# A change to a kernel

A Trainium2 kernel in raw Bass. Each change is traced through the code before it is run; then its result is given, and at the end why.

## The kernel

This version passes the check below. Parts that the changes do not touch are left out, as marked.

~~~python
from contextlib import ExitStack
import numpy as np
import concourse.bass as bass
from concourse import mybir
ALU = mybir.AluOpType
ACT = mybir.ActivationFunctionType
AX = mybir.AxisListType.X
F32 = mybir.dt.float32
BF16 = mybir.dt.bfloat16
F32R = mybir.dt.float32r
U32 = mybir.dt.uint32
P = 128
B, L = 8, 512
J = L // P
NS = 16
E, FF = 8, 512
FT = FF // P
# ... lines 18 to 21 left out
MT = E * I1 // P
# ... lines 23 to 38 left out
    ("before", [P, P]), ("ones", [P, P]), ("steps", [P, T]), ("tiles", [P, NT]),
# ... lines 40 to 46 left out
LAYER0_ONLY = {"before", "ones", "steps", "tiles", "router0"}
# ... lines 48 to 54 left out
def two_layers(nc, x, w, out, xs, ys):
    with ExitStack() as ctx:
        def sb(name, shape, dt=F32):
            return ctx.enter_context(nc.sbuf_tensor(name, shape, dt))
        def sems(names, scope=ctx):
            return [scope.enter_context(nc.semaphore(n)) for n in names.split()]
# ... lines 61 to 67 left out
        bank = [ctx.enter_context(nc.psum_tensor(f"bank{i}", [P, 2, L], F32)) for i in range(4)]
        def bk(i):
            return bank[i // 2][:, i % 2, :]
# ... lines 71 to 83 left out
        scan = scan_tiles(nc, ctx)
        gate2 = sb("gate2", [P, 2, T])
        slot2 = sb("slot2", [P, 2, T], U32)
        bias_cols = nc.dram_tensor("bias_cols", (E, P, 2 * FT), F32, kind="Internal").ap()
# ... lines 88 to 92 left out
        expert_of = only0.enter_context(nc.sbuf_tensor("expert_of", [P, NT], U32))
        token_of = only0.enter_context(nc.sbuf_tensor("token_of", [P, NT], U32))
        bias16 = only0.enter_context(nc.sbuf_tensor("bias16", [3, E * P], BF16))
        bcol = only0.enter_context(nc.sbuf_tensor("bcol", [P, E * XB // P], F32))
        w2 = only0.enter_context(nc.sbuf_tensor("w2", [P, E * FF], F32))
        ones16 = only0.enter_context(nc.sbuf_tensor("ones16", [3, P], BF16))
        xn_t_all = only0.enter_context(nc.sbuf_tensor("xn_t_all", [P, B * L], F32))
# ... lines 100 to 109 left out
        with ExitStack() as own:
# ... lines 111 to 117 left out
            with nc.Block() as block:
                @block.sync
                def _(sp):
# ... lines 121 to 126 left out
                    sp.dma_start(b2[:, :], biases.rearrange("(e k) -> e k", e=E)[:, 2 * FF:].rearrange("e (k c) -> e k c", c=E)).then_inc(setup_in, 16)
                    sp.wait_ge(setup_bias, 5)
                    for part in range(3):
                        sp.dma_start(bias16[part:part + 1, :], bias_part[:, part, :]).then_inc(setup_rows, 16)
                    sp.wait_ge(setup_done, 1)
                    sp.dma_start(bias_cols.rearrange("e p c -> p e c"),
                                 bcol[:, :].rearrange("p (e k) -> p e k", e=E)[:, :, 0:2 * FT]).then_inc(setup_rows, 16)
# ... lines 134 to 151 left out
                    nc.vector.tensor_copy(ident16[:], c["ident"][:])
# ... lines 153 to 189 left out
                def _(pe):
# ... lines 191 to 199 left out
                    nc.tensor.transpose(bk(4)[:, 0:E * XB // P], bias_rows[:, :], c["ident"][0:E * XB // P, 0:E * XB // P]).then_inc(setup_mm, 1)
# ... lines 201 to 219 left out
def scan_tiles(nc, ctx):
    def sb(name, shape, dt=F32):
        return ctx.enter_context(nc.sbuf_tensor("sc_" + name, shape, dt))
# ... lines 223 to 229 left out
class Scan:
# ... lines 231 to 233 left out
    def project(self, what, to, xn_t):
        s, c = self.s, self.c
        weight, rows, sem = {"dt": (c["wdt"][:], P, "sc_dtp"), "bc": (c["wbc"][:, 0:2 * NS], 2 * NS, "sc_bcp"),
                             "x": (c["wx"][:], P, "sc_xp"), "z": (c["wz"][:], P, "sc_zp")}[what]
        self.nc.tensor.matmul(to[0:rows, :], weight, xn_t, start=True, stop=True).then_inc(s[sem], 1)
    def project_out(self, pe, b, to):
        pe.wait_ge(self.s["sc_yz"], b + 1)
        for j in range(J):
            last = self.nc.tensor.matmul(to[:, j * P:(j + 1) * P], self.v["y"][:, 0, j * P:(j + 1) * P], self.c["wout"][:],
                                         start=True, stop=True)
        last.then_inc(self.s["sc_outp"], 1)
    def store_bc(self, sp, b):
        sp.wait_ge(self.s["sc_bc"], b + 1)
        sp.dma_start(self.bc_d[b], self.v["bc32"][:, :]).then_inc(self.s["sc_bc_out"], 16)
    def load_rows(self, eng, b, k, what):
        n = b * NC + k
        if k == 0:
            eng.wait_ge(self.s["sc_bc_out"], 16 * (b + 1))
        if n >= 2:
            eng.wait_ge(self.s["sc_ub" if what == 0 else "sc_hc"], n - 1)
        first = NS * what + PER * k
        eng.dma_start(self.v["bc_wide"][:, n % 2, what, :, :],
                      self.bc_d[b, first:first + PER, :].partition_broadcast(P)).then_inc(self.rows_in[what][n % 2], 16)
    def take_bc(self, act, b, at):
        act.wait_ge(self.s["sc_bcp"], b + 1)
        if b >= 1:
            act.wait_ge(self.s["sc_bc_out"], 16 * b)
        self.nc.scalar.activation(self.v["bc32"][:], at[0:2 * NS, :], ACT.Identity,
                                  bias=self.c["bbc"][0:2 * NS, :]).then_inc(self.s["sc_bc"], 1)
    def take_dt(self, act, b, at):
        af, v, s, c = self.nc.scalar.activation, self.v, self.s, self.c
        act.wait_ge(s["sc_dtp"], b + 1)
        if b >= 1:
            act.wait_ge(s["sc_dt"], b)
        af(v["log_dt"][:], at, ACT.Abs, bias=c["bdt"][:])
        af(v["relu_dt"][:], at, ACT.Relu, bias=c["bdt"][:]).then_inc(s["sc_dtr"], 1)
        act.wait_ge(s["sc_dtr"], b + 1)
        af(v["log_dt"][:], v["log_dt"][:], ACT.Exp, scale=-1.0).then_inc(s["sc_exp"], 1)
    def logarithm(self, act, b):
        act.wait_ge(self.s["sc_exp"], b + 1)
        self.nc.scalar.activation(self.v["log_dt"][:], self.v["log_dt"][:], ACT.Ln, bias=1.0).then_inc(self.s["sc_parts"], 1)
    def take_z(self, act, b, at):
        act.wait_ge(self.s["sc_zp"], b + 1)
        if b >= 1:
            act.wait_ge(self.s["sc_yz"], b)
        self.nc.scalar.activation(self.v["z"][:], at, ACT.Tanh, bias=self.half_bz[:], scale=0.5).then_inc(self.s["sc_z"], 1)
# ... lines 280 to 290 left out
    def make_dt(self, dve, b):
# ... lines 292 to 295 left out
        self.nc.vector.tensor_tensor(v["dt"][:], v["relu_dt"][:], v["log_dt"][:], ALU.add).then_inc(s["sc_dt"], 1)
    def make_u(self, dve, b, at):
        s, v = self.s, self.v
        dve.wait_ge(s["sc_xp"], b + 1)
        dve.wait_ge(s["sc_dt"], b + 1)
        self.nc.vector.scalar_tensor_tensor(v["u"][:], at, self.c["bx"][:], v["dt"][:], ALU.add, ALU.mult).then_inc(s["sc_u"], 1)
    def enter(self, dve, b, k):
        n, s, v = b * NC + k, self.s, self.v
        if k == 0:
            dve.wait_ge(s["sc_u"], b + 1)
# ... lines 306 to 314 left out
    def step(self, dve, b, k):
# ... lines 316 to 318 left out
        self.nc.vector.tensor_tensor_scan(merged(v["state"][:]), merged(v["a"][:, n % 2, :, :]), merged(v["ub"][:]), 0.0,
                                          ALU.mult, ALU.add).then_inc(s["sc_scan"], 1)
# ... lines 321 to 328 left out
    def add(self, dve, b, k):
# ... lines 330 to 333 left out
        self.nc.vector.tensor_tensor(v["y"][:], v["y"][:], v["ub"][:], ALU.add).then_inc(s["sc_add"], 1)
    def gate(self, dve, b):
        s, v = self.s, self.v
        dve.wait_ge(s["sc_add"], (NC - 1) * (b + 1))
        self.nc.vector.tensor_tensor(v["y"][:, 1, :], v["y"][:, 0, :], v["y"][:, 1, :], ALU.add).then_inc(s["sc_sum"], 1)
        dve.wait_ge(s["sc_sum"], b + 1)
        dve.wait_ge(s["sc_z"], b + 1)
        self.nc.vector.scalar_tensor_tensor(v["y"][:, 0, :], v["z"][:], 1.0, v["y"][:, 1, :], ALU.add, ALU.mult).then_inc(s["sc_yz"], 1)
    def finish(self, dve, b, at):
        dve.wait_ge(self.s["sc_outp"], b + 1)
        self.nc.vector.scalar_tensor_tensor(self.v["rows"][:, b % 3, :, :], at.rearrange("p (j d) -> p j d", j=J), 0.5,
                                            self.c["bout"][:].unsqueeze(1).to_broadcast([P, J, P]),
                                            ALU.mult, ALU.add).then_inc(self.s["sc_rows"], 1)
def route(nc, sems_of_stage, bk, c, x, xs, t):
    xn_t_all, eps = t["xn_t_all"], t["eps"]
    PARTS = 4
    taken = []
    with ExitStack() as own:
        def sb(name, shape, dt=F32):
            return own.enter_context(nc.sbuf_tensor(name, shape, dt))
# ... lines 354 to 382 left out
        scan = t["scan_of"]
        x_v = x.rearrange("b (j p) d -> b p j d", p=P)
        with nc.Block() as block:
            @block.sync
            def _(sp):
# ... lines 388 to 395 left out
                sp.dma_start(t["w2"][:, :].rearrange("p (e f) -> p e f", e=E),
                             t["w"]["wexp"].rearrange("p (e f) -> p e f", e=E)[:, :, 2 * FF:]).then_inc(t["late_in"], 16)
# ... lines 398 to 406 left out
                for low in (0, 64):
                    for table, name, half in ((t["cos_q"], "cos", even), (t["sin_q"], "sin", odd)):
                        rows = t["w"][name][half, :].unsqueeze(1).to_broadcast([16, 4, L])
# ... lines 410 to 415 left out
                for b in range(SCANNED, B):
                    sp.wait_ge(s["xnt_ready"], b + 1)
                    sp.dma_start(t["xnt_d"][b], xn_t_all[:, b * L:(b + 1) * L]).then_inc(t["late_in"], 16)
# ... lines 419 to 423 left out
            def _(pe):
                mm = nc.tensor.matmul
                mm(bk(5)[:, 0:P], c["ones"][:], c["before"][:], start=True, stop=True)
                mm(bk(5)[:, P:P + 1], c["before"][:], c["ones"][:, 0:1], start=True, stop=True).then_inc(s["counted_psum"], 1)
                for b in range(B + 1):
                    if b < B:
# ... lines 430 to 432 left out
                        for j in range(J):
                            last = nc.tensor.transpose(bk(b % 4)[:, j * P:(j + 1) * P], rows_all[:, b * J + j, :], c["ident"][:])
                        last.then_inc(s["xnt_psum"], 1)
                    if b >= 1:
                        pe.wait_ge(s["xnt_ready"], b)
                        for i in range(J * (b - 1), J * b):
                            last = mm(bk(4)[:, i * E:(i + 1) * E], xn_t_all[:, i * P:(i + 1) * P], c["router0"][:],
                                      start=True, stop=True)
                last.then_inc(s["logits_ready"], 1)
                scan.project("dt", bk(6), xn_t_all[:, 0:L])
                scan.project("bc", bk(7), xn_t_all[:, 0:L])
                pe.wait_ge(s["picked_ready"], 1)
                pe.wait_ge(s["lane_ready"], 1)
                mm(bk(5)[:, 0:T * E], c["before"][:], picked[:].rearrange("p a b -> p (a b)"), start=True, stop=True)
                mm(bk(0)[:, 0:T * E], c["ones"][:], picked[:].rearrange("p a b -> p (a b)"), start=True,
                   stop=True).then_inc(s["counts_psum"], 1)
                pe.wait_ge(scan.s["sc_dtr"], 1)
                scan.project("x", bk(6), xn_t_all[:, 0:L])
                pe.wait_ge(scan.s["sc_bc"], 1)
                scan.project("z", bk(7), xn_t_all[:, 0:L])
                for i in range(T):
# ... lines 454 to 456 left out
                    for k in range(2):
                        last = mm(bk(3)[:, 0:2 * NT], at_place[:, i, k, :], named[:, i, k, :, :].rearrange("p a m -> p (a m)"),
# ... lines 459 to 461 left out
            def _(act):
                af = nc.scalar.activation
                act.wait_ge(s["counted_psum"], 1)
                af(counted[:], bk(5)[:, 0:P], ACT.Copy).then_inc(s["counted_ready"], 1)
                af(lane[:], bk(5)[:, P:P + 1], ACT.Copy).then_inc(s["lane_ready"], 1)
                for b in range(B + 1):
                    if b < B:
                        act.wait_ge(s["var_ready"], b + 1)
                        af(std[:, b * J:(b + 1) * J], mv[:, b * J:(b + 1) * J, 1], ACT.Sqrt, bias=eps[:]).then_inc(s["std_ready"], 1)
                    if b >= 1:
                        act.wait_ge(s["xnt_psum"], b)
                        af(xn_t_all[:, (b - 1) * L:b * L], bk((b - 1) % 4), ACT.Copy).then_inc(s["xnt_ready"], 1)
                act.wait_ge(s["shifted"], 1)
                af(prob[:], prob[:], ACT.Exp).then_inc(s["exp_ready"], 1)
                scan.take_bc(act, 0, bk(7))
                scan.take_dt(act, 0, bk(6))
                scan.logarithm(act, 0)
                scan.take_z(act, 0, bk(7))
                act.wait_ge(s["lane_ready"], 1)
                for part in range(PARTS):
                    lo, hi = part * T // PARTS, (part + 1) * T // PARTS
                    act.wait_ge(s["tile_ready"], part + 1)
                    for i in range(lo, hi):
                        af(named[:, i, :, 0, :], at_tile[:, i, :, :], ACT.Copy, scale=float(i))
                    af(named[:, lo:hi, :, 1, :], at_tile[:, lo:hi, :, :], ACT.Copy, scale=lane[:]).then_inc(s["named_ready"], 1)
            @block.vector
            def _(dve):
# ... lines 489 to 511 left out
                for k in range(2):
                    link(v.scalar_tensor_tensor(chosen[:], rank[:], float(k), prob[:], ALU.is_equal, ALU.mult))
                    link(v.tensor_reduce(t["gate2"][:, k, 0:T].unsqueeze(2), chosen[:], AX, ALU.add))
# ... lines 515 to 518 left out
                for e in range(E):
                    last = v.tensor_tensor_scan(slot[:].rearrange("p i e -> p (i e)")[:, e * T:(e + 1) * T], c["ones"][:, 0:T],
                                                upto[:, e, :], 0.0, ALU.mult, ALU.add)
# ... lines 522 to 527 left out
                link(v.tensor_reduce(n_tiles[:].unsqueeze(2), over, AX, ALU.add))
                link(v.tensor_tensor_scan(first[:], c["ones"][:, 0:E], n_tiles[:], 0.0, ALU.mult, ALU.add))
                link(v.tensor_tensor(first[:], first[:], n_tiles[:], ALU.subtract))
                link(v.scalar_tensor_tensor(upto[:], first[:].unsqueeze(2).to_broadcast([P, E, T]), float(P), upto[:],
                                            ALU.mult, ALU.add))
                link(v.tensor_tensor(slot[:], bk(5)[:, 0:T * E].rearrange("p (i e) -> p i e", e=E),
                                     upto[:].rearrange("p e i -> p i e"), ALU.add))
                for k in range(2):
                    link(v.scalar_tensor_tensor(chosen[:], rank[:], float(k), slot[:], ALU.is_equal, ALU.mult))
                    link(v.tensor_reduce(slot_f[:, k, :].unsqueeze(2), chosen[:], AX, ALU.add))
# ... lines 538 to 543 left out
                for part in range(PARTS):
                    lo, hi = part * T // PARTS, (part + 1) * T // PARTS
# ... lines 546 to 548 left out
                                    ALU.is_equal).then_inc(s["tile_ready"], 1)
                    shape = [P, hi - lo, 2, P]
                    v.tensor_tensor(at_place[:, lo:hi, :, :], counted[:].unsqueeze(1).unsqueeze(1).to_broadcast(shape),
                                    place[:, :, lo:hi].rearrange("p k i -> p i k").unsqueeze(3).to_broadcast(shape),
                                    ALU.is_equal).then_inc(s["place_ready"], 1)
                for h in range(0, NT, 32):
                    n = min(32, NT - h)
                    reached = cmp_a[:].rearrange("p a b c -> p (a b) c")[:, 0:n, :]
                    link(v.tensor_tensor(reached, c["tiles"][:, h:h + n].unsqueeze(2).to_broadcast([P, n, E]),
                                         first[:].unsqueeze(1).to_broadcast([P, n, E]), ALU.is_ge))
                    link(v.tensor_reduce(expert_f[:, h:h + n].unsqueeze(2), reached, AX, ALU.add))
                link(v.tensor_scalar(expert_f[:], expert_f[:], -1.0, None, ALU.add))
                link(v.tensor_copy(t["expert_of"][:], expert_f[:]))
                link(v.memset(t["scan"]["a"][:, :, :, 0:1], 0.0))
                scan.make_dt(dve, 0)
                scan.make_u(dve, 0, bk(6))
                dve.wait_ge(s["tokens_psum"], 1)
                link(v.tensor_copy(token_f[:], bk(3)[:, NT:2 * NT]))
                link(v.scalar_tensor_tensor(token_f[:], bk(3)[:, 0:NT], float(P), token_f[:], ALU.mult, ALU.add))
                link(v.tensor_copy(t["token_of"][:], token_f[:]))
        nc.all_engine_barrier(sems_to_clear=span(taken))
SCAN_TILE, TILES_A_CHUNK = -3, 3
def experts0(nc, sems_of_stage, bk, c, xs, ys, t):
    w2, bias16, ones16, expert_of, wexp, bias_cols = t["w2"], t["bias16"], t["ones16"], t["expert_of"], t["w"]["wexp"], t["bias_cols"]
    xn_t_all, scan = t["xn_t_all"], t["scan_of"]
    taken = []
# ... lines 575 to 589 stand in the diff
        w_in = sems_of_stage(" ".join(f"w_in{k}" for k in range(WB)), own, taken)
        def chunk_due(m):
            n, rest = divmod(m - SCAN_TILE, TILES_A_CHUNK)
            return (n // NC, n % NC) if rest == 0 and 0 <= n < SCANNED * NC else None
        def scan_due(m):
            at = chunk_due(m)
            return at[0] if at is not None and at[1] == 0 else None
        with nc.Block() as block:
            @block.sync
            def _(sp):
                def stage(m):
                    if m >= WB:
                        sp.wait_ge(s["hid_ready"], m - WB + 1)
                    e = sp.value_load(expert_of[0:1, m:m + 1], min_val=0, max_val=E - 1)
                    sp.dma_start(wst[:, m % WB, 0:2 * FF], wexp[:, bass.ds(e * XW, 2 * FF)]).then_inc(w_in[m % WB], 16)
                    sp.dma_start(wst[:, m % WB, 2 * FF:], bias_cols[bass.ds(e, 1)].rearrange("o p c -> (o p) c")).then_inc(w_in[m % WB], 16)
                def put(k):
                    sp.wait_ge(s["yrow_ready"], (k + 1) * part)
                    rows = ys[k * (part * P):(k + 1) * (part * P)]
# ... lines 609 to 617 stand in the diff
            @block.tensor
            def _(pe):
                mm = nc.tensor.matmul
                def turn_rows(m):
# ... lines 622 to 637 stand in the diff
                    e = pe.value_load(expert_of[0:1, m:m + 1], min_val=0, max_val=E - 1)
# ... lines 639 to 647 stand in the diff
                turn_rows(1)
                for m in range(NT + 2):
                    if m < NT:
                        up(m)
                    if m + 2 < NT:
# ... lines 653 to 674 stand in the diff
                def take_rows(m):
# ... lines 676 to 685 stand in the diff
                take_rows(1)
                for m in range(NT + 2):
                    if m >= NT:
# ... lines 689 to 710 stand in the diff
                        scan.decay(act, at[0], at[1] + 1)
            @block.gpsimd
            def _(pool):
                for m in range(NT):
                    if m >= FETCHED:
                        pool.wait_ge(s["xcol_psum"], m - FETCHED + 1)
# ... lines 717 to 726 stand in the diff
                for m in range(NT, NT + 8):
                    for what, after in ((0, 6), (1, 8)):
                        if (at := chunk_due(m - after)) is not None:
                            scan.load_rows(pool, *at, what)
            @block.vector
            def _(dve):
                v = nc.vector
                for m in range(SCAN_TILE, NT + 2):
# ... lines 735 to 746 stand in the diff
                        if at[1] == NC - 1:
                            scan.gate(dve, at[0])
                    if (at := chunk_due(m)) is not None:
                        scan.enter(dve, *at)
                    if (at := chunk_due(m - 1)) is not None:
# ... lines 752 to 764 stand in the diff
    n = prob.shape[1]
    def over(col):
        return small[:, :, col:col + 1].to_broadcast([P, n, E])
    link(v.tensor_reduce(small[:, :, 0:1], prob[:], AX, ALU.max))
    v.tensor_tensor(prob[:], prob[:], over(0), ALU.subtract).then_inc(s["shifted"], 1)
    dve.wait_ge(s["exp_ready"], turn + 1)
    link(v.tensor_reduce(small[:, :, 1:2], prob[:], AX, ALU.add))
    link(v.reciprocal(small[:, :, 2:3], small[:, :, 1:2]))
    link(v.tensor_tensor(prob[:], prob[:], over(2), ALU.mult))
    other = prob[:].unsqueeze(2).to_broadcast([P, n, E, E])
    mine = prob[:].unsqueeze(3).to_broadcast([P, n, E, E])
    v.tensor_tensor(cmp_a[:], other, mine, ALU.is_gt)
    link(v.tensor_tensor(cmp_b[:], other, mine, ALU.is_equal))
    lower = c["lower"][:].rearrange("p (a b) -> p a b", a=E).unsqueeze(1).to_broadcast([P, n, E, E])
    link(v.tensor_tensor(cmp_b[:], cmp_b[:], lower, ALU.mult))
    link(v.tensor_tensor(cmp_a[:], cmp_a[:], cmp_b[:], ALU.add))
    link(v.tensor_reduce(rank[:].unsqueeze(3), cmp_a[:], AX, ALU.add))
    if not normalise:
        v.scalar_tensor_tensor(gates[:], rank[:], 1.5, prob[:], ALU.is_lt, ALU.mult).then_inc(s["gates_ready"], 1)
        return
    link(v.scalar_tensor_tensor(gates[:], rank[:], 1.5, prob[:], ALU.is_lt, ALU.mult))
    link(v.tensor_reduce(small[:, :, 3:4], gates[:], AX, ALU.add))
    link(v.reciprocal(small[:, :, 2:3], small[:, :, 3:4]))
    v.tensor_tensor(gates[:], gates[:], over(2), ALU.mult).then_inc(s["gates_ready"], 1)
SLOTS = 24
WHEN = dict(
# ... lines 791 to 794 left out
    turn_gates=41, gate_hidden=44, down=46, final=47, result=48)
SCANNED, SCAN_START, SCAN_STRIDE = 3, -14, 4
SCAN_PIECES = {
    10: dict(fetch=(-16, None), bc=(-14, 6), store=(-13, None), dt=(-8, 5), log=(-7, None), make_dt=(-4, None), x=(-3, 7),
             z=(10, 5), gate=(32, None), out=(34, 7)),
    18: dict(fetch=(-21, None), bc=(-15, 6), store=(-14, None), dt=(-15, 5), log=(-14, None), make_dt=(-4, None), x=(-1, 7),
             z=(2, 5), gate=(32, None), out=(33, 7)),
    2: dict(fetch=(-28, None), bc=(-23, 6), store=(-22, None), dt=(-6, 5), log=(-5, None), make_dt=(-4, None), x=(-1, 6),
# ... lines 803 to 809 left out
def layer1(nc, sems_of_stage, bk, bank, c, x, ys, out, t):
    vaug, wvo, scan, cos_k, sin_k, cos_q, sin_q = (t[k] for k in "vaug wvo scan_of cos_k sin_k cos_q sin_q".split())
# ... lines 812 to 814 left out
    with ExitStack() as own:
        def sb(name, shape, dt=F32):
            return own.enter_context(nc.sbuf_tensor(name, shape, dt))
# ... lines 818 to 831 left out
        turned = sb("turned", [P, 2, L])
        cmp_a, cmp_b = (turned[:, i, 0:J * E * E].rearrange("p (j a b) -> p j a b", j=J, a=E) for i in range(2))
# ... lines 834 to 870 left out
        def scan_start(b):
            return SCAN_START + SCAN_STRIDE * NC * (b - SCANNED)
        def scan_due(slot, what):
            for b in range(SCANNED, B):
                after, bank_of = SCAN_PIECES[scan_start(b) % SLOTS][what]
                if slot == scan_start(b) + after:
                    return b, bank_of
        def chunk_due(slot, after):
            n, rest = divmod(slot - after - SCAN_START, SCAN_STRIDE)
            return (SCANNED + n // NC, n % NC) if rest == 0 and 0 <= n < (B - SCANNED) * NC else None
# ... lines 881 to 884 left out
        with nc.Block() as block:
            @block.sync
            def _(sp):
# ... lines 888 to 891 left out
                def fetch_turned(b):
                    if b > SCANNED:
# ... lines 894 to 907 left out
                def maximum_rows(quad):
                    sp.wait_ge(s["nmt_ready"], quad + 1)
                    pair = 2 * (quad % 2)
                    for par in range(2):
                        row = 64 * par + KQ
                        sp.dma_start(q_all[row:row + 1, quad // 2 % 3, pair:pair + 2, :].bitcast(F32),
# ... lines 914 to 927 left out
                def spread_gates(b):
# ... lines 929 to 932 left out
                    for half in range(2):
                        sp.dma_start(gate_wide[64 * half:64 * half + 64, :, :],
                                     gate_d[b, half:E:2, :].partition_broadcast(64)).then_inc(s["gates_in"], 16)
# ... lines 936 to 938 left out
                for slot in range(SLOT0, SLOT1):
# ... lines 940 to 959 left out
                    if (at := scan_due(slot, "fetch")) is not None:
                        fetch_turned(at[0])
                    if (at := scan_due(slot, "store")) is not None:
# ... lines 963 to 967 left out
            def _(pe):
                mm = nc.tensor.matmul
                tr = nc.tensor.transpose
                ident = c["ident"]
# ... lines 972 to 977 left out
                def scores(slot):
                    quad, r = divmod(slot, 6)
                    kg, pr = divmod(r, 2)
                    b, pair = quad // 4, 2 * (quad % 2) + pr
# ... lines 982 to 987 left out
                    for kt, at in key_groups[kg]:
                        n = L - kt * P
                        for par in range(2):
                            rows = slice(64 * par, 64 * par + KD)
                            mm(bank[1][:, par, at:at + n], kk[rows, b % 2, kt * P:(kt + 1) * P],
                               q_all[rows, quad // 2 % 3, pair, kt * P:L].bitcast(F32), start=True, stop=False)
                        for par in range(2):
                            last = mm(bank[1][:, par, at:at + P], t["ident16"][:], t["mask_t16"][:], start=False, stop=True)
                    last.then_inc(s["st_psum"], 1)
                def weigh(quad, kg):
# ... lines 998 to 1004 left out
                    for kt, at in key_groups[kg]:
                        for pr in range(2):
                            for par in range(2):
                                row = 32 * (2 * pr + par)
                                last = mm(bk(4)[row:row + 32, kt * P:L], vaug[:, b % 2, kt, :],
# ... lines 1010 to 1012 left out
                def maxima(quad, j):
                    pr, g = divmod(j, KG)
                    b, pair = quad // 4, 2 * (quad % 2) + pr
# ... lines 1016 to 1020 left out
                    for i, at in query_groups[g]:
                        n = (i + 1) * P
                        for par in range(2):
                            rows = slice(64 * par, 64 * par + KQ)
                            mm(bank[0][:, par, at:at + n], q_all[rows, quad // 2 % 3, pair, i * P:(i + 1) * P], kr[rows, b % 2, 0:n],
                               start=True, stop=False)
                        for par in range(2):
                            last = mm(bank[0][:, par, at + i * P:at + n], t["ident16"][:], t["mask16"][:], start=False, stop=True)
                    last.then_inc(s["max_psum"], 1)
                def turn_maxima(quad):
                    pe.wait_ge(s["max_used"], 6 * (quad + 1))
                    to = claim(7, s["nmt_ready"], quad + 1)
                    for i in range(J):
                        last = tr(to[0:4, i * P:(i + 1) * P], neg_max[:, quad % 2, i, :], ident[:])
                    last.then_inc(s["nmt_psum"], 1)
                def rows_to_t(to, rows, sem):
                    for j in range(J):
                        last = tr(to[:, j * P:(j + 1) * P], rows[:, j, :], ident[:])
                    last.then_inc(s[sem], 1)
                def queries(b, tile):
                    pe.wait_ge(s["xrt_ready"], b + 1)
                    for kind in range(2):
                        last = mm(claim(5 + kind, s["rope_used"], 2 * b + tile + 1), wq_kind[:, kind, tile, :], xr_t[:],
                                  start=True, stop=True)
                    last.then_inc(s["rope_psum"], 1)
                def latents(b, tile):
                    mm(claim(7, s["lat_ready"], 2 * b + tile + 1), wq_kind[:, 2, tile, :], xr_t[:],
                       start=True, stop=True).then_inc(s["lat_psum"], 1)
                def gate_part(b, n, to):
                    mm(claim(to, s["silu1_ready"], (MT + 1) * b + n + 1), c["wg1"][:, n * P:(n + 1) * P], xm_t[:],
                       start=True, stop=True).then_inc(s["g1_psum"], 1)
                def up_part(b, n, to):
                    mm(claim(to, s["hm1_ready"], (MT + 1) * b + n + 1), c["wu1"][:, n * P:(n + 1) * P], xm_t[:],
                       start=True, stop=True).then_inc(s["u1_psum"], 1)
                for slot in range(SLOT0, SLOT1):
# ... lines 1056 to 1065 left out
                    if (at := scan_due(slot, "out")) is not None:
                        scan.project_out(pe, at[0], claim(at[1], scan.s["sc_rows"], at[0] + 1))
                    if (at := scan_due(slot, "z")) is not None:
                        scan.project("z", claim(at[1], scan.s["sc_z"], at[0] + 1), xn_ts[:])
                    if (at := scan_due(slot, "bc")) is not None:
                        pe.wait_ge(s["xts_in"], 16 * (at[0] - SCANNED + 1))
                        scan.project("bc", claim(at[1], scan.s["sc_bc"], at[0] + 1), xn_ts[:])
                    if (at := scan_due(slot, "dt")) is not None:
                        scan.project("dt", claim(at[1], scan.s["sc_dtr"], at[0] + 1), xn_ts[:])
                    if (at := scan_due(slot, "x")) is not None:
                        scan.project("x", claim(at[1], scan.s["sc_u"], at[0] + 1), xn_ts[:])
                    if (b := due(slot, "attention")) is not None:
                        pe.wait_ge(s["yn_ready"], 4 * (b + 1))
                        to = claim(5, s["x2_ready"], b + 1)
                        for j in range(J):
                            for g in range(4):
                                last = mm(to[:, j * P:(j + 1) * P], o[:, (4 * b + g) % HEADS_KEPT, j * P:(j + 1) * P], wvo[:, g, :], start=(g == 0), stop=(g == 3))
# ... lines 1083 to 1092 left out
                    if (b := due(slot, "key")) is not None:
                        pe.wait_ge(s["xrt_ready"], b + 1)
                        mm(claim(5, s["k_used"], b + 1), wk_kind[:, 0, :], xr_t[:], start=True, stop=True)
                        mm(claim(6, s["k_used"], b + 1), wk_kind[:, 1, :], xr_t[:], start=True, stop=True).then_inc(s["k_psum"], 1)
                    if (b := due(slot, "router")) is not None:
                        pe.wait_ge(s["xmt_ready"], b + 1)
                        to = claim(7, s["logits_used"], b + 1)
                        for j in range(J):
                            last = mm(to[:, j * E:(j + 1) * E], xm_t[:, j * P:(j + 1) * P], c["router1"][:], start=True, stop=True)
# ... lines 1102 to 1110 left out
                    if (b := due(slot, "values")) is not None:
                        to = claim(5, s["vaug_ready"], b + 1)
                        for j in range(J):
                            last = mm(to[:, j * LAT:(j + 1) * LAT], xr_t[:, j * P:(j + 1) * P], c["wlat"][:], start=True, stop=True)
# ... lines 1115 to 1136 left out
                    if (b := due(slot, "qk1")) is not None:
                        pe.wait_ge(s["xnt_ready"], b + 1)
                        mm(claim(5, s["qk1_ready"], 2 * b + 1), c["wq1"][:], xn_t[:], start=True, stop=True).then_inc(s["qk1_psum"], 1)
                        mm(claim(6, s["qk1_ready"], 2 * b + 2), c["wk1"][:], xn_t[:], start=True, stop=True).then_inc(s["qk1_psum"], 1)
# ... lines 1141 to 1181 left out
            def _(act):
                af = nc.scalar.activation
                def exponentials(slot):
# ... lines 1185 to 1190 left out
                    af(probs[:, slot % RING, :, 0:width], bank[1][:, :, 0:width], ACT.Exp, scale=0.125).then_inc(s["p_ready"], 1)
                def take_quad(quad):
# ... lines 1193 to 1195 left out
                    af(o[:, quad % HEADS_KEPT, :], bk(4), ACT.Copy).then_inc(s["o_ready"], 1)
                def take_maxima(quad):
# ... lines 1198 to 1200 left out
                    af(neg_max_t[:, quad % 2, :], bk(7)[0:4, :], ACT.Copy).then_inc(s["nmt_ready"], 1)
                def latents(b, tile):
# ... lines 1203 to 1208 left out
                    af(q_kind[:, 2, :], bk(7), ACT.Copy).then_inc(s["lat_ready"], 1)
                def silus(b, first, last_n, banks):
                    for n, at in zip(range(first, last_n), banks):
# ... lines 1212 to 1214 left out
                        af(hm[:, n, :], bk(at), ACT.Silu).then_inc(s["silu1_ready"], 1)
                for slot in range(SLOT0, SLOT1):
# ... lines 1217 to 1232 left out
                    if (b := due(slot, "silu0")) is not None:
                        act.wait_ge(s["moe0_ready"], b + 1)
                        af(grow0[:], expert_out[:, 0, :, :], ACT.Silu).then_inc(s["silu0_ready"], 1)
# ... lines 1236 to 1240 left out
                    if (b := due(slot, "turn_xn")) is not None:
                        act.wait_ge(s["xnt_psum"], b + 1)
                        af(xn_t[:], bk(5), ACT.Copy).then_inc(s["xnt_ready"], 1)
                    if (b := due(slot, "turn_xr")) is not None:
                        act.wait_ge(s["xrt_psum"], b + 1)
                        af(xr_t[:], bk(6), ACT.Copy, scale=c["ln1"][:]).then_inc(s["xrt_ready"], 1)
                    if (b := due(slot, "turn2")) is not None:
                        act.wait_ge(s["xmt_psum"], b + 1)
                        act.wait_ge(s["ssq_ready"], b + 1)
                        af(xm_t[:], bk(7), ACT.Copy, scale=c["ln2"][:]).then_inc(s["xmt_ready"], 1)
                    if (b := due(slot, "router")) is not None:
                        act.wait_ge(s["shifted"], b + 1)
                        af(prob[:], prob[:], ACT.Exp).then_inc(s["exp_ready"], 1)
                    if (b := due(slot, "key")) is not None:
                        act.wait_ge(s["kk_ready"], b + 1)
                        af(kr[:, b % 2, :], kk[:, b % 2, :], ACT.Copy).then_inc(s["kr_ready"], 1)
# ... lines 1257 to 1260 left out
                    if (b := due(slot, "values")) is not None:
                        act.wait_ge(s["vaug_psum"], b + 1)
                        af(vaug[:, b % 2, :, 0:LAT], bk(5)[:, 0:J * LAT].rearrange("p (j f) -> p j f", j=J), ACT.Copy).then_inc(s["vaug_ready"], 1)
# ... lines 1264 to 1267 left out
                    if (b := due(slot, "turn_gates")) is not None:
# ... lines 1269 to 1271 left out
                        af(gates_t, bk(6)[0:E, :], ACT.Copy).then_inc(s["gates_t_ready"], 1)
                    if (b := due(slot, "qk1")) is not None:
                        for n, to in ((0, q1), (1, k1)):
                            act.wait_ge(s["qk1_psum"], 2 * b + n + 1)
                            af(to[:], bk(5 + n), ACT.Copy, scale=(float(P) ** -0.5 if n == 0 else 1.0)).then_inc(s["qk1_ready"], 1)
                        act.wait_ge(s["v1_psum"], b + 1)
                        af(v1[:].rearrange("p j d -> p (j d)"), bk(7), ACT.Copy).then_inc(s["v1_ready"], 1)
# ... lines 1279 to 1287 left out
                    if (b := due(slot, "turn1")) is not None:
                        if b >= 2:
                            act.wait_ge(s["hm_ready"], b - 1)
                        for g in range(KG):
                            width = sum(L - kt * P for kt, _ in key_groups[g])
                            act.wait_ge(s["pt_psum"], 3 * b + g + 1)
                            af(p1_t[:, g, 0:width], bk(5 + g)[:, 0:width], ACT.Copy).then_inc(s["pt_ready"], 1)
                    if (b := due(slot, "final")) is not None:
                        act.wait_ge(s["moe_ready"], b + 1)
                        af(ffn[:], x2[:].rearrange("p j d -> p (j d)"), ACT.Silu).then_inc(s["silu_ready"], 1)
# ... lines 1298 to 1328 left out
            def _(dve):
# ... lines 1330 to 1340 left out
                def rope(b, tile):
# ... lines 1342 to 1354 left out
                    v.tensor_tensor(turned[:, 1, :], bk(6), cos_q[:], ALU.mult).then_inc(s["rope_used"], 1)
                    dve.wait_ge(s["rope_used"], 2 * b + tile + 1)
                    v.tensor_tensor(q_kind[:, 0, :], q_kind[:, 0, :], turned[:, 0, :], ALU.subtract).then_inc(s["rope_ready"], 1)
                    v.tensor_tensor(q_kind[:, 1, :], q_kind[:, 1, :], turned[:, 1, :], ALU.add).then_inc(s["rope_ready"], 1)
# ... lines 1359 to 1362 left out
                for slot in range(SLOT0, SLOT1):
# ... lines 1364 to 1397 left out
                    if (b := due(slot, "end0")) is not None:
                        dve.wait_ge(s["silu0_ready"], b + 1)
                        dve.wait_ge(scan.s["sc_rows"], b + 1)
                        link(v.tensor_tensor(grow0[:], t["scan"]["rows"][:, b % 3, :, :], grow0[:], ALU.mult))
# ... lines 1402 to 1409 left out
                    if (b := due(slot, "attention")) is not None:
# ... lines 1411 to 1413 left out
                        v.tensor_tensor(x2[:], xn[:, b % ROWS_KEPT, :, :], bk(5).rearrange("p (j d) -> p j d", j=J), ALU.add).then_inc(s["x2_ready"], 1)
# ... lines 1415 to 1432 left out
                    if (b := due(slot, "key")) is not None:
# ... lines 1434 to 1437 left out
                        v.scalar_tensor_tensor(turned[:, 0, :], bk(6), c["one_row"][:], sin_k[:], ALU.add, ALU.mult).then_inc(s["k_used"], 1)
                        dve.wait_ge(s["k_used"], b + 1)
                        v.tensor_tensor(kk[:, b % 2, :], kk[:, b % 2, :], turned[:, 0, :], ALU.add).then_inc(s["kk_ready"], 1)
                    if (b := due(slot, "router")) is not None:
                        dve.wait_ge(s["logits_psum"], b + 1)
                        v.tensor_tensor(prob[:], bk(7)[:, 0:J * E].rearrange("p (j e) -> p j e", j=J),
                                        c["bias1"][:].unsqueeze(1).to_broadcast([P, J, E]), ALU.add).then_inc(s["logits_used"], 1)
# ... lines 1445 to 1478 left out
                    if (b := due(slot, "down")) is not None:
                        dve.wait_ge(s["moe_psum"], b + 1)
                        v.tensor_tensor(x2[:], x2[:], bk(5).rearrange("p (j d) -> p j d", j=J), ALU.add).then_inc(s["moe_ready"], 1)
                    if (b := due(slot, "result")) is not None:
                        dve.wait_ge(s["silu_ready"], b + 1)
                        link(v.tensor_tensor(rows_of(ffn), srow[:, b % 2, :, :], rows_of(ffn), ALU.mult))
                        v.tensor_tensor(rows_of(ffn), rows_of(ffn), xt[:, b % 3, :, :], ALU.add).then_inc(s["out_ready"], 1)
# ... lines 1486 to 1493 left out
def shape_tables():
# ... lines 1495 to 1508 left out
    part = np.arange(96) % 32
# ... lines 1510 to 1521 left out
def lay_out(i):
# ... lines 1523 to 1533 left out
    bc = np.concatenate([i["L0_attn_WB"], i["L0_attn_WC"]], axis=1)
# ... lines 1535 to 1541 left out
    down = i["L1_ffn_Wd"].reshape(MT, P, P).transpose(1, 0, 2)
# ... lines 1543 to 1580 left out
~~~

## The check

Each version is built for the chip and then run in the instruction-level simulator with its race detector on. The run must end, and the outputs must be finite and agree with the reference within bounds. A version can fail by a data race, a semaphore race, a deadlock, NaN or inf, wrong values, a read of memory that it has not written, or a refusal by the build. The simulator fills memory that was never written with NaN and refuses most reads of bytes that still belong to an earlier tile.

## Change 1, to the kernel above

~~~diff
--- before.py
+++ after.py
@@ -575,15 +575,18 @@
     with ExitStack() as own:
         def sb(name, shape, dt=F32):
             return own.enter_context(nc.sbuf_tensor(name, shape, dt))
-        WB = 4
+        WB = 5
         PARTS = 8
         part = NT // PARTS
         xrow = sb("xrow", [P, NT, P])
         xcol = sb("xcol", [P, 3, P])
         wst = sb("wst", [P, WB, XS])
-        gel = sb("gel", [P, 2, FT, P])
-        hid = sb("hid", [P, 3, FT, P])
+        gel = sb("gel", [P, 3, FT, P])
+        hid = sb("hid", [P, 4, FT, P])
         yrow = xrow
+        turned, outputs = bk(4)[:, 0:P], bk(4)[:, P:2 * P]
+        def inner(m):
+            return ((0, 1), (2, 3), (5, 6))[m % 3]
         names = "xcol_psum xcol_ready gate_psum up_psum gel_ready hid_ready down_psum yrow_ready y_out"
         s = dict(zip(names.split(), sems_of_stage(names, own, taken)))
         tokens_in = t["tokens_in"]
@@ -609,9 +612,9 @@
                     sp.dma_start(rows.rearrange("(m p) d -> p m d", p=P), yrow[:, k * part:(k + 1) * part, :]).then_inc(s["y_out"], 16)
                 for m in range(NT):
                     stage(m)
-                    if (b := scan_due(m + 6)) is not None and b >= 1:
+                    if (b := scan_due(m + 5)) is not None and b >= 1:
                         scan.store_bc(sp, b)
-                    if m % part == WB and m > part:
+                    if m % part == 4 and m > part:
                         put(m // part - 1)
                 put(PARTS - 1)
                 sp.wait_ge(s["y_out"], 16 * PARTS)
@@ -622,16 +625,15 @@
                     pe.wait_ge(tokens_in[m % FETCHED], 16 * (m // FETCHED + 1))
                     if m >= 1:
                         pe.wait_ge(s["xcol_ready"], m)
-                    nc.tensor.transpose(bk(4)[:, 0:P], xrow[:, m, :], c["ident"][:]).then_inc(s["xcol_psum"], 1)
+                    nc.tensor.transpose(turned, xrow[:, m, :], c["ident"][:]).then_inc(s["xcol_psum"], 1)
                 def up(m):
-                    pair = 2 * (m % 2)
                     pe.wait_ge(w_in[m % WB], 32 * (m // WB + 1))
-                    if m >= 2:
-                        pe.wait_ge(s["hid_ready"], m - 1)
+                    if m >= 3:
+                        pe.wait_ge(s["hid_ready"], m - 2)
                     pe.wait_ge(s["xcol_ready"], m + 1)
                     for half, sem in ((0, "gate_psum"), (1, "up_psum")):
                         for f in range(FT):
-                            last = mm(bk(pair + half)[:, f * P:(f + 1) * P], wst[:, m % WB, half * FF + f * P:half * FF + (f + 1) * P],
+                            last = mm(bk(inner(m)[half])[:, f * P:(f + 1) * P], wst[:, m % WB, half * FF + f * P:half * FF + (f + 1) * P],
                                       xcol[:, m % 3, :], start=True, stop=True)
                         last.then_inc(s[sem], 1)
                 def down(m):
@@ -639,9 +641,9 @@
                     pe.wait_ge(s["hid_ready"], m + 1)
                     if m >= 1:
                         pe.wait_ge(s["yrow_ready"], m)
-                    mm(bk(5)[:, 0:P], ones16[:], bias16[:, bass.ds(e * P, P)], start=True, stop=False)
+                    mm(outputs, ones16[:], bias16[:, bass.ds(e * P, P)], start=True, stop=False)
                     for f in range(FT):
-                        last = mm(bk(5)[:, 0:P], hid[:, m % 3, f, :], w2[:, bass.ds(e * FF + f * P, P)],
+                        last = mm(outputs, hid[:, m % 4, f, :], w2[:, bass.ds(e * FF + f * P, P)],
                                   start=False, stop=(f == FT - 1))
                     last.then_inc(s["down_psum"], 1)
                 turn_rows(0)
@@ -653,22 +655,23 @@
                         turn_rows(m + 2)
                     if m >= 2:
                         down(m - 2)
-                    if (b := scan_due(m + 11)) is not None and b >= 1:
-                        if b >= 2:
-                            pe.wait_ge(scan.s["sc_rows"], b - 1)
-                        scan.project("dt", bk(6), xn_t_all[:, b * L:(b + 1) * L])
+                    if (b := scan_due(m + 12)) is not None and b >= 1:
                         pe.wait_ge(scan.s["sc_z"], b)
+                        scan.project("dt", bk(7), xn_t_all[:, b * L:(b + 1) * L])
+                    if (b := scan_due(m + 10)) is not None and b >= 1:
+                        pe.wait_ge(scan.s["sc_dtr"], b + 1)
                         scan.project("bc", bk(7), xn_t_all[:, b * L:(b + 1) * L])
                     if (b := scan_due(m + 3)) is not None and b >= 1:
-                        pe.wait_ge(scan.s["sc_dtr"], b + 1)
-                        scan.project("x", bk(6), xn_t_all[:, b * L:(b + 1) * L])
+                        pe.wait_ge(scan.s["sc_bc"], b + 1)
+                        scan.project("x", bk(7), xn_t_all[:, b * L:(b + 1) * L])
                     if (b := scan_due(m - 1)) is not None and b >= 1:
                         pe.wait_ge(scan.s["sc_u"], b + 1)
-                        scan.project_out(pe, b - 1, bk(6))
-                        pe.wait_ge(scan.s["sc_bc"], b + 1)
+                        scan.project_out(pe, b - 1, bk(7))
+                    if (b := scan_due(m - 3)) is not None and b >= 1:
+                        pe.wait_ge(scan.s["sc_rows"], b)
                         scan.project("z", bk(7), xn_t_all[:, b * L:(b + 1) * L])
-                pe.wait_ge(scan.s["sc_rows"], SCANNED - 1)
-                scan.project_out(pe, SCANNED - 1, bk(6))
+                pe.wait_ge(scan.s["sc_z"], SCANNED)
+                scan.project_out(pe, SCANNED - 1, bk(7))
             @block.scalar
             def _(act):
                 af = nc.scalar.activation
@@ -676,10 +679,10 @@
                     act.wait_ge(s["xcol_psum"], m + 1)
                     if m >= 3:
                         act.wait_ge(s["up_psum"], m - 2)
-                    af(xcol[:, m % 3, :], bk(4)[:, 0:P], ACT.Copy).then_inc(s["xcol_ready"], 1)
+                    af(xcol[:, m % 3, :], turned, ACT.Copy).then_inc(s["xcol_ready"], 1)
                 def take_outputs(m):
                     act.wait_ge(s["down_psum"], m + 1)
-                    af(yrow[:, m, :], bk(5)[:, 0:P], ACT.Copy).then_inc(s["yrow_ready"], 1)
+                    af(yrow[:, m, :], outputs, ACT.Copy).then_inc(s["yrow_ready"], 1)
                 scan.decay(act, 0, 0)
                 scan.decay(act, 0, 1)
                 take_rows(0)
@@ -689,22 +692,22 @@
                         take_outputs(m - 2)
                         continue
                     act.wait_ge(s["gate_psum"], m + 1)
-                    if m >= 2:
-                        act.wait_ge(s["hid_ready"], m - 1)
+                    if m >= 3:
+                        act.wait_ge(s["hid_ready"], m - 2)
                     for f in range(FT):
-                        last = af(gel[:, m % 2, f, :], bk(2 * (m % 2))[:, f * P:(f + 1) * P], ACT.Gelu,
+                        last = af(gel[:, m % 3, f, :], bk(inner(m)[0])[:, f * P:(f + 1) * P], ACT.Gelu,
                                   bias=wst[:, m % WB, 2 * FF + f:2 * FF + f + 1])
                     last.then_inc(s["gel_ready"], 1)
                     if m + 2 < NT:
                         take_rows(m + 2)
                     if m >= 2:
                         take_outputs(m - 2)
-                    if (b := scan_due(m + 10)) is not None and b >= 1:
+                    if (b := scan_due(m + 11)) is not None and b >= 1:
+                        scan.take_dt(act, b, bk(7))
+                    if (b := scan_due(m + 9)) is not None and b >= 1:
                         scan.take_bc(act, b, bk(7))
-                        scan.take_dt(act, b, bk(6))
-                    if (b := scan_due(m + 8)) is not None and b >= 1:
                         scan.logarithm(act, b)
-                    if (b := scan_due(m - 2)) is not None and b >= 1:
+                    if (b := scan_due(m - 4)) is not None and b >= 1:
                         scan.take_z(act, b, bk(7))
                     if (at := chunk_due(m + 1)) is not None and at[1] % 2 == 0:
                         scan.decay(act, *at)
@@ -717,10 +720,8 @@
                     nc.gpsimd.indirect_dma_start(
                         out=xrow[:, m, :], out_offset=None, in_=xs[0:B * L],
                         in_offset=bass.IndirectOffsetOnAxis(ap=t["token_of"][:, m:m + 1], axis=0)).then_inc(tokens_in[m % FETCHED], 16)
-                    if m < 2:
-                        scan.load_rows(pool, 0, 0, m)
-                    elif m < 4:
-                        scan.load_rows(pool, 0, 1, m - 2)
+                    if 3 <= m < 7:
+                        scan.load_rows(pool, 0, (m - 3) // 2, (m - 3) % 2)
                     for what, after in ((0, 6), (1, 8)):
                         if (at := chunk_due(m - after)) is not None and at >= (0, 2):
                             scan.load_rows(pool, *at, what)
@@ -735,12 +736,12 @@
                     if 0 <= m < NT:
                         dve.wait_ge(s["up_psum"], m + 1)
                         dve.wait_ge(s["gel_ready"], m + 1)
-                        if m >= 3:
-                            dve.wait_ge(s["down_psum"], m - 2)
+                        if m >= 4:
+                            dve.wait_ge(s["down_psum"], m - 3)
                         for f in range(FT):
-                            last = v.scalar_tensor_tensor(hid[:, m % 3, f, :], bk(2 * (m % 2) + 1)[:, f * P:(f + 1) * P],
+                            last = v.scalar_tensor_tensor(hid[:, m % 4, f, :], bk(inner(m)[1])[:, f * P:(f + 1) * P],
                                                           wst[:, m % WB, 2 * FF + FT + f:2 * FF + FT + f + 1],
-                                                          gel[:, m % 2, f, :], ALU.add, ALU.mult)
+                                                          gel[:, m % 3, f, :], ALU.add, ALU.mult)
                         last.then_inc(s["hid_ready"], 1)
                     if (at := chunk_due(m - 3)) is not None and at[1] >= 1:
                         scan.add(dve, *at)
@@ -752,13 +753,13 @@
                         scan.step(dve, *at)
                     if (at := chunk_due(m - 2)) is not None:
                         if at[1] == 0 and at[0] >= 1:
-                            scan.finish(dve, at[0] - 1, bk(6))
+                            scan.finish(dve, at[0] - 1, bk(7))
                         scan.weigh(dve, *at)
                     if (b := scan_due(m + 4)) is not None and b >= 1:
                         scan.make_dt(dve, b)
                     if (b := scan_due(m + 2)) is not None and b >= 1:
-                        scan.make_u(dve, b, bk(6))
-                scan.finish(dve, SCANNED - 1, bk(6))
+                        scan.make_u(dve, b, bk(7))
+                scan.finish(dve, SCANNED - 1, bk(7))
         nc.all_engine_barrier(sems_to_clear=span(taken))
 def top_two(v, dve, link, t, s, normalise, turn=0):
     prob, small, gates, rank, cmp_a, cmp_b, c = (t[k] for k in "prob small gates rank cmp_a cmp_b c".split())
~~~

### Trace

1. The hunks in order.
- Allocation: `WB` 4 to 5, `gel` 3 slots, `hid` 4 slots. `turned` is `bk(4)[:, 0:P]` and `outputs` is `bk(4)[:, P:2 * P]`, both in bank 4. `inner(m)` cycles over bank pairs (0,1), (2,3), (5,6).
- SP: `store_bc` at `scan_due(m + 5)`; `put` at `m % part == 4`.
- PE `turn_rows` writes `turned`; `up` writes `inner(m)` behind `hid_ready >= m - 2`.
- PE `down` writes `outputs` instead of `bk(5)` and reads `hid[:, m % 4]`.
- PE scan: dt, bc, x, out, z all move to `bk(7)` with new waits.
- ACT: `take_rows` reads `turned`, `take_outputs` reads `outputs`, Gelu uses `m % 3`, scan pieces re-timed on `bk(7)`.
- Pool: the first four `load_rows` move from m = 0..3 to m = 3..6.
- DVE: `hid` slot `m % 4`, wait `down_psum >= m - 3`; `finish` and `make_u` read `bk(7)`.

2. Geometry. Each `bank[i]` is `[P, 2, L]` fp32 with L = 512, so `bk(i)` is 2048 bytes per partition, one bank. `turned` covers bytes 0 to 511 of bank 4 and `outputs` bytes 512 to 1023, both on all 128 partitions. The Trainium skill, "PSUM — Partial Sum Buffer", states that two engines touching one bank and quadrant at once collide even on disjoint columns, and that PSUM has to be guarded by bank, not by address. So every PE write into bank 4 has to be ordered against every ACT read of bank 4.

3. Bank 4 on PE, by trip m:
- `up(m)` waits `hid_ready >= m - 2` (m >= 3) and `xcol_ready >= m + 1`.
- `turn_rows(m + 2)` waits `xcol_ready >= m + 2` and writes `turned`, then `xcol_psum` becomes m + 3.
- `down(m - 2)` waits `hid_ready >= m - 1` and `yrow_ready >= m - 2`, writes `outputs`, then `down_psum` becomes m - 1.

On ACT, trip m: Gelu, then `take_rows(m + 2)` waits `xcol_psum >= m + 3` and reads `turned`, then `take_outputs(m - 2)` waits `down_psum >= m - 1` and reads `outputs`.

4. Is `down(0)` kept apart from `take_rows(4)`? Trip m = 2: PE issues the transpose of row 4, raising `xcol_psum` to 5. ACT's `take_rows(4)` needs `xcol_psum >= 5` and `up_psum >= 2`, both met, and reads bank 4. PE goes on to `down(0)`, whose waits are `hid_ready >= 1` and, since `if m >= 1` is false, nothing on `yrow_ready`. `hid_ready >= 1` follows Gelu of trip 0 only. The completion of `take_rows(4)` is `xcol_ready` reaching 5, and PE first waits for that in `turn_rows(5)` on trip 3, after `down(0)`. In the other direction, `take_rows(4)` waits on no `down_psum`; that wait stands after it, in `take_outputs(0)`. The five matmuls into `outputs` and the ACT copy out of `turned` are unordered in bank 4.

5. Middle trip, m = 10. `down(8)` waits `hid_ready >= 9` and `yrow_ready >= 8`, which is `take_outputs(7)` on ACT's trip 9. `take_rows(12)` runs on ACT's trip 10, after it, so the same gap recurs. A second pair: `turn_rows(13)` on PE's trip 11 waits `xcol_ready >= 13`, which is `take_rows(12)`; ACT's next bank 4 instruction is `take_outputs(8)`. `up(11)` waits `hid_ready >= 9` and `xcol_ready >= 12`, both earlier. So the transpose into `turned` can overlap the read of `outputs` too. On the last trips (m >= NT - 2) no transposes remain and `yrow_ready >= m - 2` orders `down` alone. With `outputs` in bank 5 these pairs were in different banks.

6. Written-bits in bank 4. `down` opens with `start=True` and its four `start=False` matmuls follow with no transpose between them in PE's program. The Trainium skill, "TensorE: Matmul & The Clock Gate", states that matmuls start and end in program order, so the group is not broken. Clearing bits leaves the data in `turned` intact. Values hold.

7. `inner(m)` and `gel`. `up(3)` rewrites banks 0 and 1 behind `hid_ready >= 1`, raised by DVE's last read of bank 1 for m = 0, which itself followed `gel_ready >= 1`. `up(5)` rewrites banks 5 and 6 behind `hid_ready >= 3`, the m = 2 reader. Gelu for m = 3 rewrites `gel` slot 0 behind `hid_ready >= 1`. Bank 6 was last read by `make_u(dve, 0, bk(6))` in `route`, before its `all_engine_barrier`. No printed scan piece remains on bank 6 in this stage.

8. `hid` and `wst`. DVE at m = 4 rewrites slot 0 behind `down_psum >= 1`, the count after `down(0)`. `stage(5)` reuses `wst` slot 0 behind `hid_ready >= 1`, and `w_in` and `32 * (m // WB + 1)` follow `WB`. `put` still fires at remainder 4, the old value of `WB`, and waits `yrow_ready` itself.

9. Bank 7. Let M be the tile where `scan_due` returns b; M = -3 + 3·NC·b. PE order for one b:
- dt at M - 12, behind `sc_z >= b` (`take_z(b - 1)` done).
- bc at M - 10, behind `sc_dtr >= b + 1`.
- x at M - 3, behind `sc_bc >= b + 1`.
- out(b - 1) at M + 1, behind `sc_u >= b + 1`.
- z at M + 3, behind `sc_rows >= b`, from `finish(b - 1)` at DVE's M + 2.
- The final out, behind `sc_z >= SCANNED`.

Each write waits for the previous reader. ACT reads at M - 11, M - 9, M + 4; DVE at M - 2 and M + 2. `store_bc` at M - 5 waits `sc_bc` from M - 9. The next dt at M + 3·NC - 12 needs `take_z` at M + 4, which precedes it when NC > 5; NC's definition is left out, so this is not closed. The removed `sc_rows >= b - 1` wait is implied, since z(b - 1) waited for it. At DVE's M + 2, `finish` needs out at PE's M + 1, which needs `sc_yz >= b` from an earlier `gate`; no cycle appears in the printed lines.

10. Pool loads. DVE's trip -3 calls `scan.enter(0, 0)`, which presumably needs the first rows; its waits are left out. Pool reaches m = 3 either freely or behind `xcol_psum >= 4 - FETCHED`. PE transposes rows 0 to 4 with `up(0..2)` needing no `hid_ready`. At m = 6 the wait is `xcol_psum >= 7 - FETCHED`, at most 5 for FETCHED >= 2, met without DVE. FETCHED is left out. Chunks at or above (0, 2) come at m = 9 or later, keeping load order.

11. Space. Growth per partition is 2048 bytes for `gel`, 2048 for `hid`, and one `wst` slot of about (1024 + 8)·4 = 4128 bytes, roughly 8 KiB. The total cannot be formed from the printed lines, so a refusal stays possible but unshown.

12. Weighing. The certain fault is the missing order in bank 4: PE's writes of `outputs` against ACT's read of `turned` from trip 2, and PE's transpose against ACT's read of `outputs` from the next trip. No semaphore joins either pair on any schedule. Space refusal and a hang through NC or FETCHED rest on unprinted lines and rank below. The forecast is a PSUM bank conflict reported as a data race.

Verdict before the run: it fails with a data race (chance of passing: 14 in 100).

### Result

The version failed with a data race.

~~~text
PsumBankConflict: PSUM bank conflict (core 0): PE WRITE(bank2) and the earlier Activation READ(bank2) both use PSUM bank 4, partitions 0-31, and nothing orders them: the earlier instruction is Activation instruction #83 and engine PE is only synchronized with Activation instructions through #78.
Prior Instruction I-6656 : ACT Activation wait:S[up_psum]>=2 out=[dt.float32@xcol_set+128:[[384, 128], [1, 128]]] in=[dt.float32@bank2_set:[[1024, 128], [1, 128]], 0, 1, 0] func=ActivationFunctionType.Copy  update:S[xcol_ready]++1
Current Instruction I-2334 :  PE Matmult out=[dt.float32@bank2_set+128:[[1024, 128], [1, 128]]] in=[dt.bfloat16@bias16_set:R[PE_tmp_2332][[1024, 3], [1, 128]], dt.bfloat16@ones16_set:[[128, 3], [1, 128]]] start_tensor_calc=True stop_tensor_calc=False tile_size=(32, 128) tile_position=(0, 0) 
~~~

## Trying a fix

Step 4 found this: Activation instruction #83, waiting `up_psum` >= 2, is `take_rows(4)`; the PE bias matmul into bank 4 is `down(0)`, synchronized only through #78. `down` needs an `xcol_ready` wait covering every issued transpose; step 5's second pair needs `yrow_ready` in `turn_rows`.

~~~diff
--- before.py
+++ after.py
@@ -626,4 +626,6 @@
                     if m >= 1:
                         pe.wait_ge(s["xcol_ready"], m)
+                    if m >= 5:
+                        pe.wait_ge(s["yrow_ready"], m - 4)
                     nc.tensor.transpose(turned, xrow[:, m, :], c["ident"][:]).then_inc(s["xcol_psum"], 1)
                 def up(m):
@@ -642,4 +644,5 @@
                     if m >= 1:
                         pe.wait_ge(s["yrow_ready"], m)
+                    pe.wait_ge(s["xcol_ready"], min(m + 5, NT))
                     mm(outputs, ones16[:], bias16[:, bass.ds(e * P, P)], start=True, stop=False)
                     for f in range(FT):
~~~

`down(m - 2)` now follows `take_rows(m + 2)`, and `turn_rows(m + 2)` follows `take_outputs(m - 3)`, so bank 4 alternates between PE and ACT. ACT reaches both reads without the PE work that waits for them: the first precedes `take_outputs(m - 2)`, the second lies a trip back. `min` caps the count at NT for the last rows. The run got past the build, so space is settled; a fault in the re-timed scan pieces or row loads remains possible. Chance of passing: 85 in 100.

The patched version passed the check.

The run shows that the two waits together are enough: in the simulator only (it was not run on a chip), bank 4 is ordered and the stage ends with right values. The patch cures the fault. `down(m - 2)` now waits for `take_rows(m + 2)`, which stands behind Gelu of trip m on ACT. Bank sharing, `WB = 5` and the three pairs stay. Neither wait was tested alone.

## Why change 1 failed

The rule comes from the Trainium skill, "PSUM — Partial Sum Buffer": two engines on one bank and quadrant collide even on disjoint columns. Before the change `down` wrote `bk(5)`, whose only ACT reader in this stage, `take_outputs`, is covered by `yrow_ready >= m`. A chip would be harmed whenever the two accesses overlap in time: that page gives `PSUM_COLLISION`, status 1004, and mostly wrong data for the reader (not run).

The trace in hindsight. Step 4 decided it, on the bank rule of step 2. The result settles the space doubt of step 11, since the kernel built. The second pair of step 5 was not reported, as the run stopped at the first; the patched version orders it as well. That version keeps the bank 7 schedule and the Pool loads of the change, so its pass bears out steps 9 and 10 on the values of `NC` and `FETCHED`, which are left out. Step 10 also guessed at the waits of `scan.enter`, and step 11 inferred a `wst` width without `XS`. Step 1 is false in part: bc and z wrote `bk(7)` before the change too, and out(b - 1) inside the loop keeps its wait on `sc_u`.

To carry over. When a change packs two PSUM regions into one bank, check every access to either region against every access to the other by a different engine among PE, ACT and DVE, reads against reads included, wherever the two share a 32-partition quadrant. Waits written per region can leave those cross pairs unordered, and disjoint columns do not separate them.
